# A change to a kernel

A Trainium2 kernel in raw Bass. Each change is traced through the code before it is run; then its result is given, and at the end why.

## The inputs

From the reference program:

~~~python
kernel_name = 'mk_gnn_preln_d4_gnn_r16_a962d7'
~~~

The reference program's inputs, by name, type and shape:

~~~text
x: float32 [6250, 128]
src: int32 [100000]
dst: int32 [100000]
edge_attr_3: float32 [100000, 3]
L0_gnn_W1: float32 [128, 128]
L0_gnn_b1: float32 [128]
L0_gnn_W2: float32 [128, 128]
L0_gnn_b2: float32 [128]
L2_gnn_W: float32 [128, 128]
L2_gnn_b: float32 [128]
L3_gnn_W1: float32 [131, 128]
L3_gnn_b1: float32 [128]
L3_gnn_W2: float32 [128, 128]
L3_gnn_b2: float32 [128]
L3_gnn_gamma: float32 [128]
L3_gnn_beta: float32 [128]
~~~

## The kernel

This version passes the check below. Parts that the changes do not touch are left out, as marked.

~~~python
import math
import concourse.bass as bass
from concourse import mybir
from contextlib import ExitStack
P = 128
N_NODES = 6250
N_EDGES = 100000
D_EDGE = 3
TILES = 4
CHUNK = TILES * P
CHUNKS = math.ceil(N_EDGES / CHUNK)
DST_ROW = CHUNK // 2
DST_ROWS = CHUNKS * CHUNK // DST_ROW
BLOCKS = math.ceil(N_NODES / P)
GROUP = 4
NB = math.ceil(BLOCKS / GROUP) * GROUP
GROUPS = NB // GROUP
STEPS = CHUNKS + BLOCKS - 1
RING = 7
LAG = 3
PIECES = 4
PIECE = NB // PIECES
NORM_GROUPS = 6
UNROLL = 4
LONG = 12
HOTS = 4
CAPS = 8
CAP_DIM = P // CAPS
LN_EPS = 1e-5
FAR = 2 * RING
# ... lines 31 to 33 left out
CONV1, CONV2, CAPS1, CAPS2, CAPS3, MEAN, EDGE = range(7)
PASSES = range(7)
GATHERS = (CONV1, CONV2, CAPS1, MEAN, EDGE)
SLOTS = {CONV1: FAR, CONV2: FAR, CAPS1: RING, CAPS2: RING, CAPS3: RING, MEAN: FAR, EDGE: FAR}
def uses_before(p, j, kind):
    return sum(CHUNKS // SLOTS[g] for g in kind if g < p and j < SLOTS[g])
def build(nc, x_in, src_in, dst_in, dst_rows_in, row_last_in, last_row_in, last_col_in, attr_in, w1, b1, w2, b2, w_mean, b_mean,
          w_edge, b_edge, w_out, b_out, gamma, beta, out):
    fp32, bf16, i32 = mybir.dt.float32, mybir.dt.bfloat16, mybir.dt.int32
    ALU = mybir.AluOpType
    ACT = mybir.ActivationFunctionType
    AX = mybir.AxisListType.X
    ds = bass.ds
    ctx = ExitStack()
    with ctx:
        def sb(name, shape, dt=fp32):
            return ctx.enter_context(nc.sbuf_tensor(name, shape, dt))
        def psum(name, shape, dt=fp32):
            return ctx.enter_context(nc.psum_tensor(name, shape, dt))
        def sem(name):
            return ctx.enter_context(nc.semaphore(name))
# ... lines 55 to 65 left out
        wide = sb("wide", [P, 2, GROUP, P])
# ... lines 67 to 75 left out
        ring = sb("ring", [P, RING, TILES * P])
        onehot = sb("onehot", [P, HOTS, TILES, P])
        hots = sb("hots", [P, HOTS, 2, TILES * P], bf16)
        zu = sb("zu", [P, 2, TILES * P])
        wide_o = zu[:, :, :].rearrange("p i (t f) -> p i t f", f=P)
        logit = sb("logit", [P, 2, TILES * CAPS])
        prob = sb("prob", [P, 2, TILES * CAPS])
        prob_n = sb("prob_n", [P, 2, TILES * CAPS])
        psums = sb("psums", [P, 2, TILES])
        msg = sb("msg", [P, 2, TILES * P])
        attr_c = sb("attr_c", [P, 2, TILES * D_EDGE])
        attr_t = sb("attr_t", [TILES * D_EDGE, 2, P])
        last_row = sb("last_row", [1, CHUNKS], i32)
        last_col = sb("last_col", [P, 2], i32)
        iota = sb("iota", [P, 256])
        iota_c = sb("iota_c", [P, 2])
        key_row = sb("key_row", [1, CHUNKS], i32)
# ... lines 93 to 97 left out
        before = sb("before", [P, 2, 256])
# ... lines 99 to 113 left out
        WM = sb("WM", [P, P])
        WE = sb("WE", [P, P])
        WE_attr = sb("WE_attr", [TILES * D_EDGE, TILES, P])
        WO = sb("WO", [P, P])
        B1 = sb("B1", [P, P])
        B2 = sb("B2", [P, P])
        BM = sb("BM", [P, P])
        BE = sb("BE", [P, P])
        BO = sb("BO", [P, P])
        GA = sb("GA", [P, P])
        BT = sb("BT", [P, P])
# ... lines 125 to 133 left out
        tables = {p: nc.dram_tensor(f"table{p}", [NB * P, P], fp32, kind="Internal").ap() for p in GATHERS}
        hot_rows = nc.dram_tensor("hot_rows", [STEPS, P, 2 * TILES * P], bf16, kind="Internal").ap()
        z_rows = nc.dram_tensor("z_rows", [CHUNKS, P, TILES * P], fp32, kind="Internal").ap()
# ... lines 137 to 160 left out
        landed = sem("landed")
        slot_free = sem("slot_free")
        hot_ready = sem("hot_ready")
        hot16_ready = sem("hot16_ready")
        hots_saved = [sem(f"hots_saved{k}") for k in range(HOTS)]
        hots_loaded = [sem(f"hots_loaded{k}") for k in range(HOTS)]
        share_ready = sem("share_ready")
        share_seen = sem("share_seen")
        turned = sem("turned")
        hot_t_ready = sem("hot_t_ready")
        u_ready = sem("u_ready")
        zu_ready = sem("zu_ready")
        logit_ready = sem("logit_ready")
        prob_ready = sem("prob_ready")
# ... lines 175 to 179 left out
        msg_ready = sem("msg_ready")
        step_summed = sem("step_summed")
# ... lines 182 to 207 left out
        ENGINE = mybir.EngineType
        BY_TABLE = "the staircase's chunks and steps lie in these ranges for every sorted dst"
        def chunks_of(engine, s0, n):
            return nc.values_load_multi_w_load_instructions(
                chunk_tab[0:1, ds(s0, n)], engines=[engine], min_val=0, max_val=CHUNKS - 1,
                skip_runtime_bounds_check_because=BY_TABLE)[1]
        def in_range(value):
            return value & 255
        def block_of(s, chunk):
            return ((s + 0) - chunk).with_bounds(min_val=0, max_val=BLOCKS - 1)
        def ring_at(chunk, p=CAPS1):
            return (chunk % SLOTS[p]) * (TILES * P)
        def ring_of(p):
            return far_flat if SLOTS[p] == FAR else ring_flat
        def slot(p, j):
            return ring_of(p)[:, j * TILES * P:(j + 1) * TILES * P]
        class Step:
            def __init__(self, s0, k, at):
                self.s0, self.k, self.at = s0, k, at
                self.fixed = isinstance(s0, int)
            def __add__(self, c):
                return self.at(self.k + c)
            def __sub__(self, c):
                return self.at(self.k - c)
            def in_rounds(self, each, c):
                c += self.k // UNROLL * each
                if self.fixed:
                    return self.s0 // UNROLL * each + c
                return self.at((each, c))
            def back(self, d):
                return Step(self.s0, self.k - d, self.at)
        def steps_from(eng, s0, n=UNROLL):
            values = {}
            def at(c):
                if isinstance(s0, int):
                    return s0 + c
                if c not in values:
                    if isinstance(c, tuple):
                        values[c] = eng.snap(s0 * (c[0] // UNROLL) + c[1])
                    else:
                        values[c] = eng.snap(s0 + c)
                return values[c]
            return [Step(s0, k, at) for k in range(n)]
        def over_steps(eng, engine, body, lag, unroll=UNROLL):
            def rounds(s0, first, n):
                chunks = chunks_of(engine, s0 if first else s0 - UNROLL, n if first else UNROLL + n)
                off = 0 if first else UNROLL
                for k, s in enumerate(steps_from(eng, s0, n)):
                    body(s, k, lambda d, k=k: chunks[off + k - d], lambda d, k=k: not first or k >= d)
            assert (STEPS - UNROLL) % unroll == 0
            rounds(0, True, UNROLL)
            with eng.Fori(0, (STEPS - UNROLL) // unroll) as g:
                rounds(g * unroll + UNROLL, False, unroll)
            if lag:
                chunks = chunks_of(engine, STEPS - UNROLL, UNROLL)
                for k, s in enumerate(steps_from(eng, STEPS, lag)):
                    body(s, k, lambda d, k=k: chunks[UNROLL + k - d], lambda d, k=k: d > k)
        assert GROUPS % 2 == 1 and UNROLL % HOTS == 0
        def message(eng, buf, chunk, shares):
            return eng.tensor_tensor(
                msg[:, buf, :].rearrange("p (c d) -> p c d", d=CAP_DIM),
                ring_flat[:, ds(ring_at(chunk), TILES * P)].rearrange("p (c d) -> p c d", d=CAP_DIM),
                prob_n[:, shares, :].unsqueeze(2).to_broadcast([P, TILES * CAPS, CAP_DIM]), ALU.mult)
        def hots_there(s, n):
            return s.in_rounds(16, 16 * (1 + (n - 1) * (STEPS // HOTS)))
        SUM_LAG = {CAPS1: 2, CAPS2: 3, CAPS3: 3}
        def piece(buf, q):
            return buf[:, q * PIECE:(q + 1) * PIECE]
        def group_block(buf, g, t):
            return buf[:, ds(g * GROUP, GROUP), :][:, t, :]
        row_last_i = wide_t[:, 0, :, :].rearrange("p t f -> p (t f)").bitcast(i32)[:, 0:DST_ROWS]
        row_last = wide_t[:, 1, :, :].rearrange("p t f -> p (t f)")[:, 0:DST_ROWS]
        less_rows = h[:, :, :].rearrange("p b f -> p (b f)").bitcast(bf16)
        less = onehot[:, :, :, :].rearrange("p k t f -> p (k t f)").bitcast(bf16)
        def near(b):
            half, at = divmod(b, NB // 2)
            place = acc[:, :, :].rearrange("p b f -> p (b f)") if half == 0 else \
                tmp.rearrange("p b f -> p (b f)")
            return place[:, at * DST_ROW:(at + 1) * DST_ROW].bitcast(i32)
        SPLIT_ORDER = sorted(((i, q) for i in range(3) for q in range(PIECES)),
                             key=lambda iq: (2 * iq[0] + iq[1], -iq[0]))
        PART_ORDER = [iq for iq in SPLIT_ORDER if iq[0] < 2]
        CUTS = [(g, min(g + 4, GROUPS)) for g in range(0, GROUPS, 4)]
        NORMED = [0, NORM_GROUPS, 2 * NORM_GROUPS, 3 * NORM_GROUPS, 3 * NORM_GROUPS + GROUPS]
        BIAS = [(B1, b1), (B2, b2), (BM, b_mean), (BE, b_edge), (BO, b_out), (GA, gamma), (BT, beta)]
        N_W = 16 * (5 + TILES + len(BIAS) + 1)
# ... lines 294 to 336 left out
                def publish(j, q, p=p, there_sems=there_sems, per_chunk=per_chunk, same_kind=same_kind):
                    sp.wait_ge(there_sems[j], (q + 1) * per_chunk + uses_before(p, j, same_kind) * per_chunk)
                    sp.sem_inc(landed, 1)
                def free(key, j, q, p=p):
                    if p == CAPS1:
                        sp.wait_ge(z_saved[j], (q + 1) * 16)
                        sp.sem_inc(z_seen, 1)
                    sp.wait_ge(step_summed, in_range(key) + (1 + STEPS * p))
                    sp.sem_inc(slot_free, 1)
                def keys_of(c0, n):
                    return nc.values_load_multi_w_load_instructions(
                        key_row[0:1, ds(c0, n)], engines=[ENGINE.SP], min_val=0,
                        max_val=STEPS - 1, skip_runtime_bounds_check_because=BY_TABLE)[1]
                def far_round(q, first):
                    c0 = q * FAR
                    for half in range(2):
                        frees = not first or half
                        if frees:
                            keys = keys_of(c0 + (half - 1) * RING, RING)
                        for j in range(RING):
                            publish(half * RING + j, q)
                            if frees:
                                free(keys[j], None, None)
# ... lines 360 to 398 left out
        def _(pool):
            nc.gpsimd.memset(WE_attr[:, :, :], 0.0).then_inc(consts_ready, 1)
            nc.gpsimd.iota(iota[:, :], pattern=[[1, 256]], base=0, channel_multiplier=0,
                           allow_small_or_imprecise_dtypes=True).then_inc(consts_ready, 1)
            nc.gpsimd.iota(node_id[:, :], pattern=[[P, NB]], base=0, channel_multiplier=1,
                           allow_small_or_imprecise_dtypes=True).then_inc(consts_ready, 1)
            nc.gpsimd.iota(iota_c[:, :], pattern=[[P, 2]], base=0, channel_multiplier=1,
                           allow_small_or_imprecise_dtypes=True).then_inc(consts_ready, 1)
            nc.gpsimd.memset(ones[:, :], 1.0).then_inc(consts_ready, 1)
            nc.gpsimd.memset(next_row[:, :], 0.0).then_inc(ident_ready, 1)
            nc.gpsimd.memset(next_block[:, :], 0.0).then_inc(ident_ready, 1)
            nc.gpsimd.memset(ident[:, :], 0.0).then_inc(ident_ready, 1)
            nc.gpsimd.memset(ident16[:, :], 0.0).then_inc(ident_ready, 1)
            pool.wait_ge(ident_ready, 4)
            for m, base in ((ident, 0), (ident16, 0), (next_row, -1), (next_block, P - 1)):
                nc.gpsimd.affine_select(out=m[:, :], in_=m[:, :], compare_op=ALU.not_equal, fill=1.0,
                                        base=base, pattern=[[-1, P]], channel_multiplier=1)\
                  .then_inc(ident_ready, 1)
            for q in range(PIECES):
                pool.wait_ge(rows_found, q + 1)
                for b in range(q * PIECE, (q + 1) * PIECE):
                    nc.gpsimd.indirect_dma_start(
                        out=near(b), out_offset=None, in_=dst_rows_in,
                        in_offset=bass.IndirectOffsetOnAxis(ap=found_i[:, b:b + 1], axis=0))\
                      .then_inc(near_in[q], 16)
            pool.wait_ge(src_loaded, 16)
            def stage(r, half, n):
                nc.gpsimd.tensor_copy(rows_idx[:, half, 0:n, :].rearrange("p j t -> p (j t)"),
                                      src[:, ds(r * (n * TILES), n * TILES)]).then_inc(idx_staged, 1)
            def messages(m):
                G = STEPS * (CAPS1 + m)
                def body(s, k, chunk, have):
                    pool.wait_ge(step_summed, s + (G - 1))
                    pool.wait_ge(share_ready, s + (G + 1))
                    pool.sem_inc(share_seen, 1)
                    message(nc.gpsimd, k % 2, chunk(0), k % 2).then_inc(msg_ready, 1)
                over_steps(pool, ENGINE.Pool, body, 0, LONG)
            for n, p in enumerate(GATHERS):
                before_this = CHUNKS * p
                slots, rounds = SLOTS[p], CHUNKS // SLOTS[p]
                staged_before = sum(CHUNKS // SLOTS[g] for g in GATHERS[:n])
                def round_of(r, half, first, last, p=p, before_this=before_this, slots=slots,
                             staged_before=staged_before):
                    pool.wait_ge(idx_staged, r + (1 + staged_before))
                    pool.sem_inc(idx_seen, 1)
                    for j in range(slots):
                        if not first:
                            pool.wait_ge(slot_free, r * slots + (before_this + j + 1 - slots))
                            pool.sem_inc(free_seen, 1)
                        if j == slots - 1 and not last:
# ... lines 449 to 455 left out
                if before_this:
                    pool.wait_ge(slot_free, before_this)
                stage(0, 0, slots)
                pool.wait_ge(table_stored, 16 * len(CUTS) * (n + 1))
                round_of(0, 0, True, False)
                round_of(1, 1, False, False)
# ... lines 462 to 466 left out
                if p == CAPS1:
                    for m in (1, 2):
                        messages(m)
            pool.wait_ge(slot_free, CHUNKS * EDGE + 1)
            nc.gpsimd.tensor_tensor(x[:, :, :], x[:, :, :], BT[:, :].unsqueeze(1).to_broadcast([P, NB, P]),
                                    ALU.add).then_inc(beta_added, 1)
        @block.tensor
        def _(pe):
# ... lines 475 to 488 left out
                def turn(g, i):
                    pe.wait_ge(node_in, g + (base + 1))
                    for t in range(GROUP):
                        last = nc.tensor.transpose(node_tp[i][:, t * P:(t + 1) * P], wide[:, i, t, :],
                                                   ident[:, :])
                    last.then_inc(node_turned, 1)
                def multiply(g, i):
                    pe.wait_ge(node_t, g + (base + 1))
                    if not (isinstance(g, int) and g + base < 2):
                        pe.wait_ge(node_out, g + (base - 1))
                    for t in range(GROUP):
                        last = nc.tensor.matmul(node_prod[i][:, t * P:(t + 1) * P],
                                                lhsT=wide_t[:, i, t, :], rhs=weights[:, :],
                                                start=True, stop=True)
                    last.then_inc(node_mm, 1)
# ... lines 504 to 514 left out
            def sum_step(s, k, p, rows, sums=ps_sum):
                pe.wait_ge(hot_ready, s + (1 + STEPS * p))
                if not (s.fixed and s + STEPS * p < len(sums)):
                    pe.wait_ge(step_added, s + (STEPS * p + 1 - len(sums)))
                for t in range(TILES):
                    last = nc.tensor.matmul(sums[k % len(sums)][:, 0:P], lhsT=onehot[:, k % HOTS, t, :],
                                            rhs=rows(t), start=(t == 0), stop=(t == TILES - 1))
                last.then_inc(step_summed, 1)
            def plain_pass(p):
                def body(s, k, chunk, have):
                    pe.wait_ge(landed, in_range(chunk(0)) + (1 + CHUNKS * p))
                    rows = ring_of(p)[:, ds(ring_at(chunk(0), p), TILES * P)]
                    sum_step(s, k, p, lambda t: rows[:, t * P:(t + 1) * P], plain_sums)
                over_steps(pe, ENGINE.PE, body, 0)
            def caps_pass(n, p):
                G = STEPS * p
                lag = SUM_LAG[p]
                def body(s, k, chunk, have):
                    if have(0):
                        if p == CAPS1:
                            pe.wait_ge(hot16_ready, s + (G + 1))
                            for t in range(TILES):
                                last = nc.tensor.transpose(ps_t[k % 2][:, t * P:(t + 1) * P],
                                                           hots[:, k % HOTS, 0, t * P:(t + 1) * P],
                                                           ident16[:, :])
                            last.then_inc(turned, 1)
                            pe.wait_ge(hot_t_ready, s + (G + 1))
                        else:
                            pe.wait_ge(hots_loaded[k % HOTS], hots_there(s, n))
                        if p > CAPS1 or have(2):
                            pe.wait_ge(zu_ready, s + (G - 1))
                        parts = parts_flat[:, ds(block_of(s, chunk(0)) * (3 * P), 3 * P)]
                        for t in range(TILES):
                            for i in range(3):
                                last = nc.tensor.matmul(
                                    ps_u[k % 2][:, t * P:(t + 1) * P],
                                    lhsT=hots[:, k % HOTS, 1, t * P:(t + 1) * P],
                                    rhs=parts[:, i * P:(i + 1) * P], start=(i == 0), stop=(i == 2))
                        last.then_inc(u_ready, 1)
                    if have(lag):
                        pe.wait_ge(msg_ready, s + (G + 1 - lag))
                        sum_step(s.back(lag), k - lag, p,
                                 lambda t: msg[:, (k - lag) % 2, t * P:(t + 1) * P])
                over_steps(pe, ENGINE.PE, body, lag, UNROLL if p == CAPS1 else LONG)
            def edge_pass():
                G = STEPS * EDGE
                def body(s, k, chunk, have):
                    if have(0):
                        pe.wait_ge(attr_ready, s + (G + 1))
                        nc.tensor.transpose(ps_a[0:TILES * D_EDGE, 0:P], attr_c[:, k % 2, :],
                                            ident[:, :]).then_inc(attr_turned, 1)
                        pe.wait_ge(attr_t_ready, s + (G + 1))
                        if have(2):
                            pe.wait_ge(pre_ready, s + (G - 1))
                        nc.tensor.matmul(ps_u[k % 2][:, :], lhsT=attr_t[:, k % 2, :],
                                         rhs=WE_attr_flat, start=True, stop=True).then_inc(attr_mm, 1)
                    if have(2):
                        pe.wait_ge(msg_ready, s + (G - 1))
                        sum_step(s.back(2), k - 2, EDGE, lambda t: msg[:, k % 2, t * P:(t + 1) * P])
                over_steps(pe, ENGINE.PE, body, 2)
# ... lines 575 to 592 left out
        def _(act):
            roots = [0]
            def root(buf):
                roots[0] += 1
                act.wait_ge(root_in, roots[0])
                nc.scalar.activation(buf, buf, ACT.Sqrt).then_inc(root_out, 1)
            def node_product(m, ahead=None):
                base = GROUPS * m
                def one(g, i):
                    act.wait_ge(node_turned, g + (base + 1))
                    if not (isinstance(g, int) and g + base < 2):
                        act.wait_ge(node_mm, g + (base - 1))
                    nc.scalar.activation(wide_t[:, i, :, :].rearrange("p t f -> p (t f)"), node_tp[i][:, :],
                                         ACT.Copy).then_inc(node_t, 1)
# ... lines 607 to 621 left out
            def norm_rows(source, to, func=ACT.Relu, groups=NORM_GROUPS):
                root(small[:, 2, :])
                norms[0] += 1
                act.wait_ge(moments_ready, norms[0])
                if not groups:
                    return
                with act.Fori(0, groups) as g:
                    norm_group(source, to, func, g)
            def norm_group(source, to, func, g):
                for t in range(GROUP):
                    last = nc.scalar.activation(group_block(to, g, t), group_block(source, g, t), func,
                                                bias=group_block(shift_cols, g, t),
                                                scale=group_block(rstd_cols, g, t))
                last.then_inc(blocks_normed, 1)
# ... lines 636 to 638 left out
                def squares(q):
                    nc.scalar.activation(piece(tmp, q), piece(buf, q), ACT.Square).then_inc(squared, 1)
                def roots_of(q):
                    act.wait_ge(caps_summed, PIECES * n + q + 1)
                    cols = caps_sq[:, q * PIECE * CAPS:(q + 1) * PIECE * CAPS]
                    nc.scalar.activation(cols, cols, ACT.Sqrt).then_inc(caps_rooted, 1)
# ... lines 645 to 670 left out
            for n, p in enumerate((CAPS1, CAPS2, CAPS3)):
                G = STEPS * p
                def load(s, k):
                    act.dma_start(hots[:, k % HOTS, :, :].rearrange("p i n -> p (i n)"),
                                  hot_rows[ds(s + 0, 1), :, :].rearrange("s p n -> (s p) n"))\
                       .then_inc(hots_loaded[k % HOTS], 16)
                def save(s, k):
                    act.wait_ge(hot_t_ready, s + (G + 1))
                    act.dma_start(hot_rows[ds(s + 0, 1), :, :].rearrange("s p n -> (s p) n"),
                                  hots[:, k % HOTS, :, :].rearrange("p i n -> p (i n)"))\
                       .then_inc(hots_saved[k % HOTS], 16)
                def body(s, k, have, first=False, n=n, p=p, G=G):
                    if have(0) and p == CAPS1:
                        if not first:
                            act.wait_ge(hots_saved[k % HOTS], s.in_rounds(16, 0))
                        act.wait_ge(hot_ready, s + (G + 1))
                        nc.scalar.activation(hots[:, k % HOTS, 0, :],
                                             onehot[:, k % HOTS, :, :].rearrange("p t f -> p (t f)"),
                                             ACT.Copy).then_inc(hot16_ready, 1)
                        if have(1):
                            save(s.back(1), k - 1)
                        act.wait_ge(turned, s + (G + 1))
                        nc.scalar.activation(hots[:, k % HOTS, 1, :], ps_t[k % 2][:, :], ACT.Copy)\
                          .then_inc(hot_t_ready, 1)
                    if have(1):
                        act.wait_ge(logit_ready, s + G)
                        nc.scalar.activation(prob[:, (k - 1) % 2, :], logit[:, (k - 1) % 2, :], ACT.Exp)\
                          .then_inc(prob_ready, 1)
                    if p != CAPS1 and have(1):
                        act.wait_ge(hots_loaded[(k - 1) % HOTS], hots_there(s.back(1), n))
                        act.wait_ge(step_summed, s + (G - HOTS))
                        nc.scalar.activation(onehot[:, (k - 1) % HOTS, :, :].rearrange("p t f -> p (t f)"),
                                             hots[:, (k - 1) % HOTS, 0, :], ACT.Copy).then_inc(hot_ready, 1)
                        if not (s.fixed and s + 3 >= STEPS):
                            act.wait_ge(hot_ready, s + G)
                            load(s.back(-3), k + 3)
                if p != CAPS1:
                    if p == CAPS2:
                        for k in range(HOTS):
                            act.wait_ge(hots_saved[k], 16 * (STEPS // HOTS))
                    for k, s in enumerate(steps_from(act, 0)):
                        load(s, k)
# ... lines 713 to 729 left out
            G = STEPS * EDGE
            def body(s, k, have):
                if have(0):
                    act.wait_ge(attr_turned, s + (G + 1))
                    nc.scalar.activation(attr_t[:, k % 2, :], ps_a[0:TILES * D_EDGE, 0:P], ACT.Copy)\
                      .then_inc(attr_t_ready, 1)
                if have(1):
                    act.wait_ge(pre_ready, s + G)
                    if have(3):
                        act.wait_ge(step_summed, s + (G - 2))
                    nc.scalar.activation(msg[:, (k - 1) % 2, :], zu[:, (k - 1) % 2, :], ACT.Gelu)\
                      .then_inc(msg_ready, 1)
            for k, s in enumerate(steps_from(act, 0)):
                body(s, k, lambda d, k=k: k >= d)
# ... lines 744 to 750 left out
        def _(dve):
            links = [0]
            V = nc.vector
            def link(ins):
                links[0] += 1
                ins.then_inc(chain, 1)
                dve.wait_ge(chain, links[0])
            def each_group(body, first=0):
                with dve.Fori(first, GROUPS) as g:
                    for t in range(GROUP):
                        last = body(g, t)
                    last.then_inc(chain, 1)
                links[0] += GROUPS - first
                dve.wait_ge(chain, links[0])
            roots = [0]
            def root():
                roots[0] += 1
                dve.wait_ge(root_out, roots[0])
            def per_row(rows, shape):
                return rows.unsqueeze(2).to_broadcast(shape)
            def per_feature(tile, n):
                return tile[:, :].unsqueeze(1).to_broadcast([P, n, P])
            def moments(buf, g, t):
                return V.bn_stats(group_block(stats, g, t), group_block(buf, g, t))
# ... lines 775 to 802 left out
                def first(g, i):
                    if not (isinstance(g, int) and g + base < 2):
                        dve.wait_ge(node_turned, g + (base - 1))
                    prepare(g, wide[:, i, :, :]).then_inc(node_in, 1)
                def second(g, i):
                    dve.wait_ge(node_mm, g + (base + 1))
                    finish(g, node_prod[i][:, :].rearrange("p (t f) -> p t f", f=P), wide_o[:, i, :, :])\
                        .then_inc(node_out, 1)
                    if moments_of is not None and not (isinstance(g, int) and g == 0):
                        dve.wait_ge(node_out, g + base)
                        for t in range(GROUP):
                            moments(moments_of, g - 1, t)
# ... lines 815 to 830 left out
            def mark(done):
                V.tensor_scalar(small[:, 7, 0:1], small[:, 6, 0:1], 1.0, None, ALU.mult)\
                 .then_inc(done, 1)
            def blocks(buf, g):
                return buf[:, ds(g * GROUP, GROUP), :]
            def rows(buf, g):
                return per_row(buf[:, ds(g * GROUP, GROUP)], [P, GROUP, P])
            pairs = sem("pairs")
            def pair_in(g, ins, m_base):
                ins.then_inc(pairs, 1)
                dve.wait_ge(pairs, g + (m_base + 1))
            def hot(s, k, chunk, p):
                row0 = s + 0
                if not (s.fixed and s + STEPS * p < HOTS):
                    dve.wait_ge(step_summed, s + (STEPS * p + 1 - HOTS))
                V.scalar_tensor_tensor(out=onehot[:, k % HOTS, :, :],
                                       in0=per_row(dst[:, ds(chunk * TILES, TILES)], [P, TILES, P]),
                                       scalar=minus_row0[:, ds(row0, 1)],
                                       in1=iota[:, 0:P].unsqueeze(1).to_broadcast([P, TILES, P]),
                                       op0=ALU.add, op1=ALU.is_equal).then_inc(hot_ready, 1)
            def add_step(s, k, chunk, p, sums=ps_sum):
                place = block_of(s, chunk) * P
                if not s.fixed:
                    place = dve.snap(place)
                at = ds(place, P)
                dve.wait_ge(step_summed, s + (STEPS * p + 1))
                if not (s.fixed and s + STEPS * p == 0):
                    dve.wait_ge(step_added, s + STEPS * p)
                V.tensor_tensor(acc_flat[:, at], sums[k % len(sums)][:, 0:P], acc_flat[:, at], ALU.add)\
                 .then_inc(step_added, 1)
            def plain_pass(p):
                ahead = len(plain_sums) - 1
                def body(s, k, chunk, have):
                    if have(0):
                        hot(s, k, chunk(0), p)
                    if have(ahead):
                        add_step(s.back(ahead), k - ahead, chunk(ahead), p, plain_sums)
                over_steps(dve, ENGINE.DVE, body, ahead)
                dve.wait_ge(step_added, STEPS * (p + 1))
# ... lines 870 to 926 left out
            def scale_in(g, into):
                return V.tensor_tensor(into, blocks(acc, g), rows(dinv, g), ALU.mult)
            def conv1_out(g, product, scratch):
                pair_in(g, V.tensor_tensor(scratch, product, per_feature(B1, GROUP), ALU.add), 0)
                return V.tensor_tensor(blocks(acc, g), scratch, rows(dinv, g), ALU.mult)
# ... lines 932 to 935 left out
            def conv2_out(g, product, scratch):
                pair_in(g, V.tensor_tensor(scratch, product, per_feature(B2, GROUP), ALU.add), GROUPS)
                return V.tensor_tensor(blocks(x, g), blocks(x, g), scratch, ALU.add)
            node_product(1, scale_in, conv2_out, x)
            layernorm(x, h)
            def norm_caps(n, buf):
                def sums(q):
                    dve.wait_ge(squared, PIECES * n + q + 1)
                    V.tensor_reduce(cols(q), piece(tmp, q).rearrange("p b (c d) -> p (b c) d", d=CAP_DIM),
                                    AX, ALU.add).then_inc(caps_summed, 1)
                def cols(q):
                    return caps_sq[:, q * PIECE * CAPS:(q + 1) * PIECE * CAPS]
                def divide(q):
                    dve.wait_ge(caps_rooted, PIECES * n + q + 1)
                    link(V.tensor_scalar(cols(q), cols(q), 1e-12, None, ALU.max))
                    link(V.reciprocal(cols(q), cols(q)))
                    caps = piece(buf, q).rearrange("p b (c d) -> p (b c) d", d=CAP_DIM)
                    V.tensor_tensor(caps, caps, per_row(cols(q), [P, PIECE * CAPS, CAP_DIM]), ALU.mult)\
                     .then_inc(caps_normed, 1)
# ... lines 955 to 960 left out
            def make_parts(n, source):
                for i, q in PART_ORDER:
                    dve.wait_ge(part_out, len(PART_ORDER) * n + PART_ORDER.index((i, q)) + 1)
                    if i == 0:
                        to, rest = piece(acc, q), piece(source, q)
                    else:
                        dve.wait_ge(rest_out, len(PART_ORDER) * n + PART_ORDER.index((0, q)) + 1)
                        to, rest = piece(u_parts, q)[:, :, 2, :], piece(acc, q)
                    V.tensor_tensor(to, rest, piece(u_parts, q)[:, :, i, :], ALU.subtract)\
                     .then_inc(rest_out, 1)
            def caps_pass(n, p):
                G = STEPS * p
                lag = SUM_LAG[p] + 1
                def body(s, k, chunk, have):
                    one, two = (k - 1) % 2, (k - 2) % 2
                    def sum_exps():
                        dve.wait_ge(prob_ready, s + (G - 1))
                        V.tensor_reduce(psums[:, two, :],
                                        prob[:, two, :].rearrange("p (t c) -> p t c", c=CAPS), AX, ALU.add)\
                         .then_inc(exp_summed, 1)
                    def invert():
                        dve.wait_ge(exp_summed, s + (G - 1))
                        V.reciprocal(psums[:, two, :], psums[:, two, :]).then_inc(exp_inverted, 1)
                    def share():
                        dve.wait_ge(exp_inverted, s + (G - 1))
                        if p != CAPS1 and have(4):
                            dve.wait_ge(msg_ready, s + (G - 3))
                        V.tensor_tensor(prob_n[:, two, :].rearrange("p (t c) -> p t c", c=CAPS),
                                        prob[:, two, :].rearrange("p (t c) -> p t c", c=CAPS),
                                        per_row(psums[:, two, :], [P, TILES, CAPS]), ALU.mult)\
                         .then_inc(share_ready, 1)
                    if have(0) and p == CAPS1:
                        hot(s, k, chunk(0), p)
                    if have(2) and p == CAPS1:
                        sum_exps()
                    if have(1):
                        place = ring_at(chunk(1))
                        if not s.fixed:
                            place = dve.snap(place)
                        dve.wait_ge(landed, in_range(chunk(1)) + (1 + CHUNKS * p))
                        dve.wait_ge(u_ready, s + G)
                        V.tensor_tensor(zu[:, one, :], ps_u[one][:, :],
                                        ring_flat[:, ds(place, TILES * P)], ALU.mult)\
                         .then_inc(zu_ready, 1)
                    if have(2) and p != CAPS1:
                        sum_exps()
                    if have(2):
                        invert()
                    if have(1):
                        dve.wait_ge(zu_ready, s + G)
                        V.tensor_reduce(logit[:, one, :],
                                        zu[:, one, :].rearrange("p (c d) -> p c d", d=CAP_DIM), AX, ALU.add)\
                         .then_inc(logit_ready, 1)
                    if have(2):
                        share()
                    if p != CAPS1 and s.fixed and s.s0 == 0 and k == 2:
                        dve.wait_ge(acc_started, PIECES * (n + 1))
                    if have(lag):
                        add_step(s.back(lag), k - lag, chunk(lag), p)
                    if have(2) and p == CAPS1:
                        dve.wait_ge(share_ready, s + (G - 1))
                        message(V, two, chunk(2), two).then_inc(msg_ready, 1)
                over_steps(dve, ENGINE.DVE, body, lag, UNROLL if p == CAPS1 else LONG)
                dve.wait_ge(step_added, STEPS * (p + 1))
            exp_summed = sem("exp_summed")
            exp_inverted = sem("exp_inverted")
            for done in (zu_ready, logit_ready, msg_ready, share_ready, exp_summed, exp_inverted):
                dve.sem_inc(done, STEPS * CAPS1)
            mark(caps_in)
            norm_caps(0, h)
            make_parts(0, h)
            for n, p in enumerate((CAPS1, CAPS2, CAPS3)):
# ... lines 1033 to 1047 left out
            def mean_in(g, into):
                return V.tensor_tensor(into, blocks(acc, g), rows(rdeg, g), ALU.mult)
            def mean_out(g, product, scratch):
                pair_in(g, V.tensor_tensor(scratch, product, per_feature(BM, GROUP), ALU.add), 2 * GROUPS)
                return V.scalar_tensor_tensor(out=blocks(x, g), in0=scratch, scalar=0.0, in1=blocks(x, g),
                                              op0=ALU.max, op1=ALU.add)
            node_product(2, mean_in, mean_out, x)
            layernorm(None, h)
            def whole_in(source):
                return lambda g, into: V.tensor_scalar(into, blocks(source, g), 1.0, None, ALU.mult)
            def normed_in(g, into):
                dve.wait_ge(blocks_normed, g + (NORMED[3] + 1))
                return whole_in(h)(g, into)
            def edge_rows(g, product, scratch):
                return V.tensor_tensor(blocks(acc, g), product, per_feature(BE, GROUP), ALU.add)
# ... lines 1063 to 1071 left out
            G = STEPS * EDGE
# ... lines 1073 to 1091 left out
            def out_rows(g, product, scratch):
                return V.tensor_tensor(blocks(h, g), blocks(h, g), product, ALU.add)
# ... lines 1094 to 1103 left out
def kernel(**inputs):
# ... lines 1105 to 1109 left out
    def by_chunk(a, fill):
        padded = np.full((CHUNKS * CHUNK,) + a.shape[1:], fill, a.dtype)
        padded[:N_EDGES] = a
        return padded.reshape(CHUNKS, P, -1).transpose(1, 0, 2).reshape(P, -1)
# ... lines 1114 to 1134 left out
    args = [nc.dram_tensor(k, v.shape, mybir.dt.from_np(v.dtype), kind="ExternalInput").ap()
            for k, v in arrays.items()]
    out = nc.dram_tensor("out", [P, NB * P], mybir.dt.float32, kind="ExternalOutput").ap()
# ... lines 1138 to 1141 left out
~~~

## The check

Each version is built for the chip and then run in the instruction-level simulator with its race detector on. The run must end, and the outputs must be finite and agree with the reference within bounds. A version can fail by a data race, a semaphore race, a deadlock, NaN or inf, wrong values, a read of memory that it has not written, or a refusal by the build. The simulator fills memory that was never written with NaN and refuses most reads of bytes that still belong to an earlier tile. The race detector takes semaphore waits and drains, with what follows from them, as order. Queue order serves between TensorE's matmuls and transposes, except in the row-tile case below; on another engine it does not order a compute instruction's write after an earlier compute instruction's read, whatever the distance. It also counts as data races, when nothing orders them, two engines on one PSUM bank and 32-partition quadrant, reads included; two matmuls from different row tiles of one tiling mode into one bank and quadrant; and two Pool instructions in which different Q7 cores both read or both write the same 16 partitions, the cores being counted from each operand's start partition. A wait on an engine's compute instruction covers its earlier compute instructions. Most reads of SBUF or PSUM bytes last written under another tensor's name are refused, padding included.

## Change 1, to the kernel above

~~~diff
--- before.py
+++ after.py
@@ -79,10 +79,11 @@
         zu = sb("zu", [P, 2, TILES * P])
         wide_o = zu[:, :, :].rearrange("p i (t f) -> p i t f", f=P)
         logit = sb("logit", [P, 2, TILES * CAPS])
-        prob = sb("prob", [P, 2, TILES * CAPS])
+        prob = sb("prob", [P, HOTS, TILES * CAPS])
         prob_n = sb("prob_n", [P, 2, TILES * CAPS])
-        psums = sb("psums", [P, 2, TILES])
+        psums = sb("psums", [P, HOTS, TILES])
         msg = sb("msg", [P, 2, TILES * P])
+        msgs = [msg[:, 0, :], msg[:, 1, :], *(wide[:, i, :, :].rearrange("p t f -> p (t f)") for i in range(2))]
         attr_c = sb("attr_c", [P, 2, TILES * D_EDGE])
         attr_t = sb("attr_t", [TILES * D_EDGE, 2, P])
         last_row = sb("last_row", [1, CHUNKS], i32)
@@ -164,6 +165,10 @@
         hot16_ready = sem("hot16_ready")
         hots_saved = [sem(f"hots_saved{k}") for k in range(HOTS)]
         hots_loaded = [sem(f"hots_loaded{k}") for k in range(HOTS)]
+        exp_summed = sem("exp_summed")
+        exp_inverted = sem("exp_inverted")
+        pair_summed = sem("pair_summed")
+        pair_inverted = sem("pair_inverted")
         share_ready = sem("share_ready")
         share_seen = sem("share_seen")
         turned = sem("turned")
@@ -249,28 +254,29 @@
                 return values[c]
             return [Step(s0, k, at) for k in range(n)]
         def over_steps(eng, engine, body, lag, unroll=UNROLL):
-            def rounds(s0, first, n):
-                chunks = chunks_of(engine, s0 if first else s0 - UNROLL, n if first else UNROLL + n)
-                off = 0 if first else UNROLL
+            window = UNROLL * max(1, math.ceil(lag / UNROLL))
+            def rounds(s0, n, back):
+                chunks = chunks_of(engine, s0 - back if back else s0, back + n)
                 for k, s in enumerate(steps_from(eng, s0, n)):
-                    body(s, k, lambda d, k=k: chunks[off + k - d], lambda d, k=k: not first or k >= d)
-            assert (STEPS - UNROLL) % unroll == 0
-            rounds(0, True, UNROLL)
-            with eng.Fori(0, (STEPS - UNROLL) // unroll) as g:
-                rounds(g * unroll + UNROLL, False, unroll)
+                    body(s, k, lambda d, k=k: chunks[back + k - d], lambda d, s=s: not s.fixed or s + 0 >= d)
+            heads = next(n for n in range(window // UNROLL, STEPS) if (STEPS - n * UNROLL) % unroll == 0)
+            for head in range(heads):
+                rounds(head * UNROLL, UNROLL, min(head * UNROLL, window))
+            with eng.Fori(0, (STEPS - heads * UNROLL) // unroll) as g:
+                rounds(g * unroll + heads * UNROLL, unroll, window)
             if lag:
-                chunks = chunks_of(engine, STEPS - UNROLL, UNROLL)
+                chunks = chunks_of(engine, STEPS - window, window)
                 for k, s in enumerate(steps_from(eng, STEPS, lag)):
-                    body(s, k, lambda d, k=k: chunks[UNROLL + k - d], lambda d, k=k: d > k)
+                    body(s, k, lambda d, k=k: chunks[window + k - d], lambda d, k=k: d > k)
         assert GROUPS % 2 == 1 and UNROLL % HOTS == 0
         def message(eng, buf, chunk, shares):
             return eng.tensor_tensor(
-                msg[:, buf, :].rearrange("p (c d) -> p c d", d=CAP_DIM),
+                msgs[buf].rearrange("p (c d) -> p c d", d=CAP_DIM),
                 ring_flat[:, ds(ring_at(chunk), TILES * P)].rearrange("p (c d) -> p c d", d=CAP_DIM),
                 prob_n[:, shares, :].unsqueeze(2).to_broadcast([P, TILES * CAPS, CAP_DIM]), ALU.mult)
         def hots_there(s, n):
             return s.in_rounds(16, 16 * (1 + (n - 1) * (STEPS // HOTS)))
-        SUM_LAG = {CAPS1: 2, CAPS2: 3, CAPS3: 3}
+        SUM_LAG = {CAPS1: 2, CAPS2: 4, CAPS3: 4}
         def piece(buf, q):
             return buf[:, q * PIECE:(q + 1) * PIECE]
         def group_block(buf, g, t):
@@ -427,11 +433,17 @@
                                       src[:, ds(r * (n * TILES), n * TILES)]).then_inc(idx_staged, 1)
             def messages(m):
                 G = STEPS * (CAPS1 + m)
+                pairs_before = STEPS // 2 * (m - 1)
                 def body(s, k, chunk, have):
-                    pool.wait_ge(step_summed, s + (G - 1))
+                    pool.wait_ge(pair_inverted, s.in_rounds(UNROLL // 2, k % UNROLL // 2 + (1 + pairs_before)))
+                    nc.gpsimd.tensor_tensor(prob_n[:, k % 2, :].rearrange("p (t c) -> p t c", c=CAPS),
+                                            prob[:, k % HOTS, :].rearrange("p (t c) -> p t c", c=CAPS),
+                                            psums[:, k % HOTS, :].unsqueeze(2).to_broadcast([P, TILES, CAPS]),
+                                            ALU.mult).then_inc(share_ready, 1)
                     pool.wait_ge(share_ready, s + (G + 1))
                     pool.sem_inc(share_seen, 1)
-                    message(nc.gpsimd, k % 2, chunk(0), k % 2).then_inc(msg_ready, 1)
+                    pool.wait_ge(step_summed, s + (G + 1 - HOTS))
+                    message(nc.gpsimd, k % HOTS, chunk(0), k % 2).then_inc(msg_ready, 1)
                 over_steps(pool, ENGINE.Pool, body, 0, LONG)
             for n, p in enumerate(GATHERS):
                 before_this = CHUNKS * p
@@ -529,6 +541,7 @@
             def caps_pass(n, p):
                 G = STEPS * p
                 lag = SUM_LAG[p]
+                slots = 2 if p == CAPS1 else HOTS
                 def body(s, k, chunk, have):
                     if have(0):
                         if p == CAPS1:
@@ -554,7 +567,7 @@
                     if have(lag):
                         pe.wait_ge(msg_ready, s + (G + 1 - lag))
                         sum_step(s.back(lag), k - lag, p,
-                                 lambda t: msg[:, (k - lag) % 2, t * P:(t + 1) * P])
+                                 lambda t: msgs[(k - lag) % slots][:, t * P:(t + 1) * P])
                 over_steps(pe, ENGINE.PE, body, lag, UNROLL if p == CAPS1 else LONG)
             def edge_pass():
                 G = STEPS * EDGE
@@ -692,18 +705,22 @@
                         act.wait_ge(turned, s + (G + 1))
                         nc.scalar.activation(hots[:, k % HOTS, 1, :], ps_t[k % 2][:, :], ACT.Copy)\
                           .then_inc(hot_t_ready, 1)
+                    if have(0) and p != CAPS1:
+                        act.wait_ge(hots_loaded[k % HOTS], hots_there(s, n))
+                        act.wait_ge(step_summed, s + (G + 1 - HOTS))
+                        nc.scalar.activation(onehot[:, k % HOTS, :, :].rearrange("p t f -> p (t f)"),
+                                             hots[:, k % HOTS, 0, :], ACT.Copy).then_inc(hot_ready, 1)
+                        if not (s.fixed and s + HOTS >= STEPS):
+                            act.wait_ge(u_ready, s + (G + 1))
+                            act.wait_ge(hot_ready, s + (G + 1))
+                            load(s.back(-HOTS), k)
                     if have(1):
                         act.wait_ge(logit_ready, s + G)
-                        nc.scalar.activation(prob[:, (k - 1) % 2, :], logit[:, (k - 1) % 2, :], ACT.Exp)\
+                        if p != CAPS1:
+                            act.wait_ge(msg_ready, s + (G - HOTS))
+                        slots = 2 if p == CAPS1 else HOTS
+                        nc.scalar.activation(prob[:, (k - 1) % slots, :], logit[:, (k - 1) % 2, :], ACT.Exp)\
                           .then_inc(prob_ready, 1)
-                    if p != CAPS1 and have(1):
-                        act.wait_ge(hots_loaded[(k - 1) % HOTS], hots_there(s.back(1), n))
-                        act.wait_ge(step_summed, s + (G - HOTS))
-                        nc.scalar.activation(onehot[:, (k - 1) % HOTS, :, :].rearrange("p t f -> p (t f)"),
-                                             hots[:, (k - 1) % HOTS, 0, :], ACT.Copy).then_inc(hot_ready, 1)
-                        if not (s.fixed and s + 3 >= STEPS):
-                            act.wait_ge(hot_ready, s + G)
-                            load(s.back(-3), k + 3)
                 if p != CAPS1:
                     if p == CAPS2:
                         for k in range(HOTS):
@@ -971,6 +988,7 @@
             def caps_pass(n, p):
                 G = STEPS * p
                 lag = SUM_LAG[p] + 1
+                pairs_before = STEPS // 2 * (n - 1)
                 def body(s, k, chunk, have):
                     one, two = (k - 1) % 2, (k - 2) % 2
                     def sum_exps():
@@ -983,12 +1001,29 @@
                         V.reciprocal(psums[:, two, :], psums[:, two, :]).then_inc(exp_inverted, 1)
                     def share():
                         dve.wait_ge(exp_inverted, s + (G - 1))
-                        if p != CAPS1 and have(4):
-                            dve.wait_ge(msg_ready, s + (G - 3))
                         V.tensor_tensor(prob_n[:, two, :].rearrange("p (t c) -> p t c", c=CAPS),
                                         prob[:, two, :].rearrange("p (t c) -> p t c", c=CAPS),
                                         per_row(psums[:, two, :], [P, TILES, CAPS]), ALU.mult)\
                          .then_inc(share_ready, 1)
+                    def sum_pair():
+                        at = (k - 3) % HOTS
+                        dve.wait_ge(prob_ready, s + (G - 1))
+                        dve.wait_ge(share_ready, s + (G - 5))
+                        V.tensor_reduce(psums[:, at:at + 2, :],
+                                        prob[:, at:at + 2, :].rearrange("p i (t c) -> p i t c", c=CAPS),
+                                        AX, ALU.add).then_inc(pair_summed, 1)
+                    def invert_pair():
+                        at = (k - 3) % HOTS
+                        dve.wait_ge(pair_summed, s.in_rounds(UNROLL // 2, k % UNROLL // 2 + pairs_before))
+                        V.reciprocal(psums[:, at:at + 2, :], psums[:, at:at + 2, :]).then_inc(pair_inverted, 1)
+                    def logits():
+                        if have(1):
+                            dve.wait_ge(zu_ready, s + G)
+                            if p != CAPS1:
+                                dve.wait_ge(prob_ready, s + (G - 2))
+                            V.tensor_reduce(logit[:, one, :],
+                                            zu[:, one, :].rearrange("p (c d) -> p c d", d=CAP_DIM), AX, ALU.add)\
+                             .then_inc(logit_ready, 1)
                     if have(0) and p == CAPS1:
                         hot(s, k, chunk(0), p)
                     if have(2) and p == CAPS1:
@@ -1002,28 +1037,28 @@
                         V.tensor_tensor(zu[:, one, :], ps_u[one][:, :],
                                         ring_flat[:, ds(place, TILES * P)], ALU.mult)\
                          .then_inc(zu_ready, 1)
-                    if have(2) and p != CAPS1:
-                        sum_exps()
-                    if have(2):
+                    if have(2) and p == CAPS1:
                         invert()
-                    if have(1):
-                        dve.wait_ge(zu_ready, s + G)
-                        V.tensor_reduce(logit[:, one, :],
-                                        zu[:, one, :].rearrange("p (c d) -> p c d", d=CAP_DIM), AX, ALU.add)\
-                         .then_inc(logit_ready, 1)
-                    if have(2):
+                    if p == CAPS1:
+                        logits()
+                    if have(2) and p == CAPS1:
                         share()
                     if p != CAPS1 and s.fixed and s.s0 == 0 and k == 2:
                         dve.wait_ge(acc_started, PIECES * (n + 1))
+                    whole_pair = p != CAPS1 and k % 2 and have(2) and have(3)
+                    if whole_pair:
+                        sum_pair()
                     if have(lag):
                         add_step(s.back(lag), k - lag, chunk(lag), p)
+                    if whole_pair:
+                        invert_pair()
+                    if p != CAPS1:
+                        logits()
                     if have(2) and p == CAPS1:
                         dve.wait_ge(share_ready, s + (G - 1))
                         message(V, two, chunk(2), two).then_inc(msg_ready, 1)
                 over_steps(dve, ENGINE.DVE, body, lag, UNROLL if p == CAPS1 else LONG)
                 dve.wait_ge(step_added, STEPS * (p + 1))
-            exp_summed = sem("exp_summed")
-            exp_inverted = sem("exp_inverted")
             for done in (zu_ready, logit_ready, msg_ready, share_ready, exp_summed, exp_inverted):
                 dve.sem_inc(done, STEPS * CAPS1)
             mark(caps_in)
~~~

### Trace

1. The diff, hunk by hunk.
- Buffers: `prob` grows from 2 to 4 slots and `psums` from 2 to 4. `msgs` names two halves of `msg` and two of `wide`.
- Semaphores: `exp_summed` and `exp_inverted` move up; `pair_summed` and `pair_inverted` are new.
- `over_steps`: a `window` of chunk history, several fixed `heads`, a `have` that uses absolute steps, and a longer tail window.
- `message` writes `msgs[buf]`; `SUM_LAG` is 4 for CAPS2 and CAPS3.
- Pool `messages`: waits on `pair_inverted`, writes `prob_n`, waits on `step_summed`, writes four message slots.
- PE `caps_pass`: reads `msgs[(k - lag) % slots]`.
- ACT: the `onehot` copy and reload move to `have(0)`; Exp writes four slots in CAPS2 and CAPS3.
- DVE: `sum_pair`, `invert_pair` and `logits` replace the per-step sums and shares outside CAPS1.

2. Constants. CHUNKS = ceil(100000/512) = 196, BLOCKS = 49, STEPS = 244, UNROLL = 4, LONG = 12, HOTS = 4, G = 244p. CAPS2 is 3, so G = 732.

3. Does `over_steps` still index chunks rightly? DVE in CAPS2 has lag 5, so `window` = 8. `heads` is the first n ≥ 2 with (244 − 4n) % 12 = 0. 236 leaves 8, 232 leaves 4, 228 leaves 0, so `heads` = 4. The heads cover steps 0 to 15 with backs 0, 4, 8, 8. The loop has 19 trips from 16, and 16 + 228 = 244. At head 1, k = 1, d = 5 the index is 4 + 1 − 5 = 0; at k = 0 `have(5)` is 4 ≥ 5, false. In the loop at k = 0 the index is 8 − 5 = 3. The tail takes k = 0 to 4, with index 8 + k − 5 from 3 to 7. PE (lag 4) and Pool (lag 0) have window 4 and one head, then 20 trips from step 4. Every s0 is a multiple of 4, so k % 4 and k % 2 match the absolute step. The indices hold.

4. How many pairs? `whole_pair` needs odd k, `have(2)` and `have(3)`. It is first true at s = 3 (slots 0, 1), then 5 (slots 2, 3), and last at tail k = 1, s = 245 (steps 242, 243, slots 2, 3). Tail k = 3 fails `have(2)`. That gives 122 pairs, equal to `STEPS // 2`, so `pairs_before` is 0 and 122.

5. Does Pool wait for the right pair? The line is `pool.wait_ge(pair_inverted, s.in_rounds(UNROLL // 2, k % UNROLL // 2 + (1 + pairs_before)))`. With fixed s0 = 0: k = 0, 1 give 1 and k = 2, 3 give 2, which is right. In the loop s0 is a runtime value. `in_rounds` then does `c += self.k // UNROLL * each` and returns `self.at((each, c))`, and `at` computes `eng.snap(s0 * (c[0] // UNROLL) + c[1])`. Here `c[0]` is 2 and `2 // 4` is 0, so s0 drops out. The callers for `hots_loaded` and `hots_saved` pass 16, where 16 // 4 = 4 and s0 · 4 is correct.

6. Values in Pool's first loop trip, CAPS2, s0 = 4:
- k = 0 (step 4): waits for 1, needs 3.
- k = 4 (step 8): waits for 3, needs 5.
- k = 11 (step 15): waits for 6, needs 8.
In the second trip, s0 = 16, k = 0 waits for 1 and needs 9. In the last trip, s0 = 232, k = 11 waits for 6 and needs 122. The loop's waits at steps 4 and 5 ask for less than the 2 already seen at step 3.

7. Does another wait order Pool's step 4 read? Its `prob_n` instruction reads `prob[:, 0, :]` and `psums[:, 0, :]` directly after the weak wait. The waits before it are Pool's own: `share_ready` at least G + 4 and `step_summed` at least G + 0 at step 3. The wait `step_summed` ≥ G + 1 of step 4 stands after this read, and reaches only the sum of step 0. The writer of `prob` slot 0 for step 4 is ACT at s = 5, which waits for `logit_ready` ≥ G + 5 and `msg_ready` ≥ G + 1. The latter asks only for message 0. The writer of `psums` slot 0 for steps 4 and 5 is DVE at s = 7, after `share_ready` ≥ G + 2, and its reciprocal follows. None of these is ordered before or after Pool's step 4 read. This is a data race on SBUF between Pool and ACT, and between Pool and DVE.

8. Does the DVE side share the flaw? `invert_pair` waits with `s.in_rounds(UNROLL // 2, k % UNROLL // 2 + pairs_before)`. In heads, s = 3 gives 1, s = 5 gives 2, s = 15 gives 7: correct. In the loop at s0 = 16, k = 1 it gives 0 where 8 is needed. The `add_step` between waits for `step_added` of an earlier step, not for the reduce. The Trainium skill's VectorE page says the DRAIN does not make a same-engine read after write safe. So the reciprocal's read of `psums` lacks an order after the reduce too.

9. Could the intended schedule lock before that point? Weak waits cannot add a hang. DVE `logits` at s asks for prob s − 3, which ACT makes in its step s − 2 from logit s − 3 and message s − 7. ACT's reload at s asks for u(s), which needs zu(s − 2) from DVE step s − 1, and that needs prob s − 3. Pair (s − 5, s − 4) is inverted at DVE step s − 2, before sum s − 5 is awaited at s. No cycle shows.

10. Does ACT's first `hot_ready` increment in CAPS2 mix with DVE's last ones? In CAPS1, ACT waited for `hot_ready` ≥ s + G + 1 up to the last step, so those increments are already in. The slot itself is covered by `step_summed` ≥ G − 3, which includes step 240.

11. Other accesses. The last reload guard needs s = 240 fixed; the old guard already needed 241 to 243 fixed, and the loop that sets this lies in left-out lines. Pool reads only SBUF operands. `msgs[2]` and `msgs[3]` stay under the name `wide` for writer and reader. Four slots suit Pool's `step_summed` ≥ s + G − 3, which covers the PE read of step s − 4.

12. Weighing. CAPS1 keeps its orders and reaches CAPS2; the four fixed Pool steps are right. Step 4 then has no wait that orders its `prob` and `psums` reads against the ACT and DVE writers, and this is so on every schedule. Wrong shares could follow, but the missing order comes first for a race detector. A refusal of a `snap` of `s0 * 0 + c` is a remote alternative. The forecast is a data race at Pool's share multiply in CAPS2.

Verdict before the run: it fails with a data race (chance of passing: 3 in 100).

### Result

The version failed with a data race.

~~~text
RaceCondition: Single-core race (core 0)
READ(prob) without proper synchronization with prior op WRITE(prob) which is Activation instruction #1114, but this READ is only synchronized with Activation instructions through #1111.
Prior Instruction I-12823 : ACT Activation wait:S[msg_ready]>=R[Activation_tmp_12783] out=[dt.float32@prob_set:[[128, 128], [1, 32]]] in=[dt.float32@logit_set:[[64, 128], [1, 32]], 0, 1, 0] func=ActivationFunctionType.Exp  update:S[prob_ready]++1
Current Instruction I-5593 :  PL TensorTensor wait:S[pair_inverted]>=1 out=[dt.float32@prob_n_set:[[64, 128], [1, 32]]] in=[dt.float32@prob_set:[[128, 128], [1, 32]], dt.float32@psums_set:[[16, 128], [1, 4], [0, 8]]] op=AluOpType.mult  update:S[share_ready]++1
~~~

## Trying a fix

Steps 5 to 8 found this fault: the read of `prob` by I-5593 is Pool's share multiply, and its `S[pair_inverted]>=1` is step 6's count, which leaves Exp I-12823 (#1114) unordered. `invert_pair` has the same slip. The repair can count rounds without dividing `each` by `UNROLL`.

~~~diff
--- before.py
+++ after.py
@@ -242,5 +242,5 @@
             def back(self, d):
                 return Step(self.s0, self.k - d, self.at)
-        def steps_from(eng, s0, n=UNROLL):
+        def steps_from(eng, s0, n=UNROLL, turn=None):
             values = {}
             def at(c):
@@ -249,5 +249,6 @@
                 if c not in values:
                     if isinstance(c, tuple):
-                        values[c] = eng.snap(s0 * (c[0] // UNROLL) + c[1])
+                        scaled = s0 * (c[0] // UNROLL) if turn is None else turn * c[0]
+                        values[c] = eng.snap(scaled + c[1])
                     else:
                         values[c] = eng.snap(s0 + c)
@@ -256,7 +257,7 @@
         def over_steps(eng, engine, body, lag, unroll=UNROLL):
             window = UNROLL * max(1, math.ceil(lag / UNROLL))
-            def rounds(s0, n, back):
+            def rounds(s0, n, back, turn=None):
                 chunks = chunks_of(engine, s0 - back if back else s0, back + n)
-                for k, s in enumerate(steps_from(eng, s0, n)):
+                for k, s in enumerate(steps_from(eng, s0, n, turn)):
                     body(s, k, lambda d, k=k: chunks[back + k - d], lambda d, s=s: not s.fixed or s + 0 >= d)
             heads = next(n for n in range(window // UNROLL, STEPS) if (STEPS - n * UNROLL) % unroll == 0)
@@ -264,5 +265,5 @@
                 rounds(head * UNROLL, UNROLL, min(head * UNROLL, window))
             with eng.Fori(0, (STEPS - heads * UNROLL) // unroll) as g:
-                rounds(g * unroll + heads * UNROLL, unroll, window)
+                rounds(g * unroll + heads * UNROLL, unroll, window, g * (unroll // UNROLL) + heads)
             if lag:
                 chunks = chunks_of(engine, STEPS - window, window)
~~~

Pool's loop waits become 3 at step 4 and 9 at step 16, and DVE's inversion at step 17 waits for 8, as the pairs require. The 16-count waits keep their values. True waits could now expose a deadlock, but each pair is inverted before its messages are awaited. Registers replace former constants, which adds some pressure, and left-out users of `wide` or `share_seen` remain a risk. A pass is more likely than not. Chance of passing: 77 in 100.

The patched version passed the check.

The run confirms that counting rounds directly orders Pool's share and DVE's reciprocal, and that the build accepts the register-held counts; the patched version was not run on a chip. It cures the fault and gives up no overlap or other part of the change. The two waits were not mended in separate runs. `at` still divides where `turn` is None; the printed callers there pass 16, which `UNROLL` divides. ACT's loop over steps, which may take that path, lies in left-out lines.

## Why change 1 failed

The deciding rule is the check's: only waits and drains, with what follows from them, order one engine's read after another's write. Before the change DVE made the shares, behind `exp_inverted` at `s + (G - 1)`, a count without division, and Pool's `share_ready` wait followed each share. A chip could be harmed: no other wait holds Pool's read behind ACT's write or DVE's reciprocal, and the skill calls the engines unsynchronized.

The trace in hindsight. The trace's forecast was right; steps 5 to 7 decided it and hold. Step 9 is false where it says that zu(s − 2) "needs prob s − 3". The DVE waits issued before that zu reach at most prob s − 4, through `sum_pair` at an odd s − 2, otherwise s − 5; its no-cycle conclusion survives, and the passing run agrees. Step 8 leaves out that the skill measured one intervening DVE op as removing the stale read; in the loop `add_step` stands there, so that second fault is checked order more than shown chip harm. The patched version mends it too. The failing run settles step 12's remote alternative: the build accepts the constant wait. Step 11's reload guard rested on left-out lines.

To carry over. When a helper that scales a loop variable by integer division gets a new argument, check that the divisor divides it, evaluate its runtime branch as well as its fixed branch, and compare the awaited count with the needed one in the first loop trip and in a later one.
